# A change to a kernel

A Trainium2 kernel in raw Bass. Each change is traced through the code before it is run; then its result is given, and at the end why.

## The inputs

From the reference program:

~~~python
kernel_name = 'mk_xattn_ffn_d2_seqx_r4_353de1'
~~~

The reference program's inputs, by name, type and shape:

~~~text
x: float32 [8, 256, 512]
ctx_2048: float32 [8, 256, 512]
L0_xattn_theta_w: float32 [128, 256]
L0_xattn_theta_b: float32 [128]
L0_xattn_phi_w: float32 [128, 256]
L0_xattn_phi_b: float32 [128]
L0_xattn_g_w: float32 [128, 256]
L0_xattn_g_b: float32 [128]
L0_xattn_ln_gamma: float32 [128, 512]
L0_xattn_ln_beta: float32 [128, 512]
L0_xattn_out_w: float32 [256, 128]
L0_xattn_out_b: float32 [256]
L0_ffn_w_gating: float32 [2, 512, 2048]
L0_ffn_w_linear: float32 [2048, 512]
L1_xattn_gamma: float32 []
L1_ffn_gate_w: float32 [8, 512]
L1_ffn_gate_b: float32 [8]
L1_ffn_bias: float32 [8]
L1_ffn_w1: float32 [8, 352, 512]
L1_ffn_b1: float32 [8, 352]
L1_ffn_w2: float32 [8, 512, 352]
L1_ffn_b2: float32 [8, 512]
~~~

## The kernel

This version passes the check below. Parts that the changes do not touch are left out, as marked.

~~~python
import math
from contextlib import ExitStack
from dataclasses import dataclass
import concourse.bass as bass
from concourse import mybir
F32 = mybir.dt.float32
BF16 = mybir.dt.bfloat16
F8 = mybir.dt.float8e4
U32 = mybir.dt.uint32
ALU = mybir.AluOpType
ACT = mybir.ActivationFunctionType
AX = mybir.AxisListType
P = 128
EPS = 1e-5
# ... lines 15 to 20 stand in the diff
        return
    eng.wait_ge(sem, value)
def wait_apart(eng, *counts):
    for sem, value in counts:
        wait(eng, sem, value)
    eng.nop(nofuse=True)
class Room:
    def __init__(self, *areas):
        self.areas, self.at = areas, [0] * len(areas)
    def take(self, shape, dt=F32):
        count = math.prod(shape[1:])
        words = -(-count * (2 if dt == BF16 else 4) // 32) * 8
        k = next(k for k, area in enumerate(self.areas) if self.at[k] + words <= area.shape[1])
        at = self.at[k]
        self.at[k] += words
        view = self.areas[k][:, at:at + words]
        view = (view.bitcast(dt) if dt != F32 else view)[:, 0:count]
        if len(shape) == 3:
            return view.rearrange("p (a b) -> p a b", a=shape[1])
        if len(shape) == 4:
            return view.rearrange("p (a b c) -> p a b c", a=shape[1], b=shape[2])
        return view
@dataclass
class LastBatch:
    batches: int
    tensor: object
    output: object
    stored: object
    scalar: object
    vector: object
    gpsimd: object
class Banks:
    def __init__(self, nc, st, D):
        def ps(name, shape):
            return st.enter_context(nc.psum_tensor("ps_" + name, shape, F32))
        self.R = [ps(f"r{k}", [P, D]) for k in range(2)]
        self.A = ps("a", [P, 2, D])
        self.ST = [ps(f"st{k}", [P, D]) for k in range(2)]
        self.PV, self.SM = ps("pv", [P, D]), ps("sm", [P, D])
def latent_attention(nc, block, banks, G, late, early, X, ident_b, ones_f, mean_f, neg_half, x_in, ctx_in, w, load_ffn, fill, constants, const_ok, B, S, D, L, st):
    DC = S // P
    TC = D // P
    if True:
        def sb(name, shape, dt=F32):
            return early.take(shape, dt)
        def kept(name, shape, dt=F32):
            return late.take(shape, dt)
        def sem(name):
            return st.enter_context(nc.semaphore("l0_" + name))
        wt = sb("wt", [P, 3, DC, L])
        ctxb = [sb(f"ctx{k}", [P, DC, D]) for k in range(2)]
        wth, wtl = sb("wth", [P, 2, DC, L], BF16), sb("wtl", [P, 2, DC, L], BF16)
        xln = sb("xln", [P, DC, D])
        xh = [sb(f"xh{k}", [P, DC, D], BF16) for k in range(2)]
        xl = [sb(f"xl{k}", [P, DC, D], BF16) for k in range(2)]
        st6 = sb("st6", [P, DC, 6])
        mv = sb("mv", [P, DC, 2])
        veps = sb("veps", [P, DC])
        rstd = sb("rstd", [P, DC])
        theta_h, theta_l = sb("theta_h", [L, D], BF16), sb("theta_l", [L, D], BF16)
        phi_h, phi_l = sb("phi_h", [L, D], BF16), sb("phi_l", [L, D], BF16)
        gx = sb("gx", [P, TC, L])
        pt = sb("pt", [P, TC, D])
        psa = sb("psa", [P, D])
        psb = sb("psb", [P, D])
        negm = sb("negm", [P, TC])
        mhl = sb("mhl", [P, TC, 2], BF16)
        mrow = sb("mrow", [P, D], BF16)
        ones_b = sb("ones_b", [P, P], BF16)
        ln_s, r0, sr, rs = (sb(n, [L, D]) for n in ("ln_s", "recip", "sr", "rs"))
        wo = kept("wo", [L, S])
        bias = kept("bias", [P, 5])
        gamma = kept("gamma", [L, D])
        beta = kept("beta", [L, D])
        tx, txb, h = kept("tx", [L, D]), kept("txb", [L, D]), kept("h", [L, D])
        tst = kept("tst", [L, 6])
        tmv = kept("tmv", [L, 2])
        dev = kept("dev", [L, 2])
        trs = kept("trs", [L, 1])
        mu = kept("mu", [L, 1])
        R, ST, PV, SM = banks.R, banks.ST, banks.PV, banks.SM
        A = [banks.A[:, k, :] for k in range(2)]
        x_ok = [sem(f"x{k}") for k in range(3)]
        theta_in, out_in, norm_in, ones_ok, wo_in = (sem(n) for n in ("theta_in", "out_in", "norm_in", "ones_ok", "wo_in"))
        w_in = [sem("phi_in"), sem("g_in")]
        ctx_ok = [sem("ctx_ok0"), sem("ctx_ok1")]
        ctx_first = sem("ctx_first")
        stat_ok, aggr_ok, rstd_ok, ln_ok, ctx_added = sem("stat"), sem("aggr"), sem("rstd"), sem("ln"), sem("ctxadd")
        wth_ok, wtl_ok, xh_ok, xl_ok = sem("wth"), sem("wtl"), sem("xh"), sem("xl")
        theta_ps, phi_ps, g_ps, g_ok = (sem(n) for n in ("thps", "phps", "gps", "gok"))
        high_ok, low_ok = sem("high"), sem("low")
        ln_s_ok, r0_ok, sr_ok = sem("ln_s"), sem("r0"), sem("sr")
        a_ps, max_ok, mhi_ok, mlo_ok, mrow_ps, mrow_ok = (sem(n) for n in ("aps", "max", "mhi", "mlo", "mrps", "mrok"))
        st_ps, exp_ok, half_sum, row_sum, pv_ps, sum_ps = (sem(n) for n in ("stps", "exp", "hsum", "rsum", "pvps", "sumps"))
        recip_ok, tx_ok, txb_ok, tstat_ok, taggr_ok, mean_ps = (sem(n) for n in ("rec", "tx", "txb", "tstat", "taggr", "meanps"))
        dev_ok, var_ps, trs_ok = (sem(n) for n in ("dev", "varps", "trs"))
        var_ok, veps_ok = sem("var"), sem("veps")
        t1_ok, bet_ok, h_ok, out_ps, res_ok = (sem(n) for n in ("t1", "bet", "h", "outps", "res"))
        def steps(eng, step):
            step(0, 0, 0, True, False, False, True)
            step(1, 1, 0, True, True, False, True)
            with eng.Fori(1, B // 2 - 1) as pair:
                step(pair * 2, 0, pair, True, True, True, True)
                step(pair * 2 + 1, 1, pair, True, True, True, True)
            step(B - 2, 0, B // 2 - 1, True, True, True, True)
            step(B - 1, 1, B // 2 - 1, True, True, True, False)
        @block.sync
        def _(sp):
            for c in range(DC):
                sp.dma_start(X[:, c, :], x_in[:, c, :]).then_inc(x_ok[0], 16)
            sp.dma_start(wt[:, 0], w["theta_w"].rearrange("(c p) l -> p c l", p=P)).then_inc(theta_in, 16)
            def load(i, par):
                wait(sp, theta_ps, i - 1)
                wait(sp, ctx_added, i - 1)
                sp.dma_start(ctxb[par][:, :, :], ctx_in[:, bass.ds(i * DC, DC), :]).then_inc(ctx_ok[par], 16)
                if not isinstance(i, int) or i:
                    fill(sp, (i - 1) * FILL, FILL)
            assert DC == 2
            for c, loaded in enumerate((ctx_first, ctx_ok[0])):
                sp.dma_start(ctxb[0][:, c, :], ctx_in[:, c, :]).then_inc(loaded, 16)
            for k, name in ((1, "phi_w"), (2, "g_w")):
                sp.dma_start(wt[:, k], w[name].rearrange("(c p) l -> p c l", p=P)).then_inc(w_in[k - 1], 16)
            sp.dma_start(X[:, DC:2 * DC, :], x_in[:, DC:2 * DC, :]).then_inc(x_ok[1], 16)
            sp.dma_start(gamma[:, :], w["ln_gamma"]).then_inc(norm_in, 16)
            sp.dma_start(beta[:, :], w["ln_beta"]).then_inc(norm_in, 16)
            sp.wait_ge(const_ok, 7)
            load(1, 1)
            sp.dma_start(X[:, 2 * DC:B * DC, :], x_in[:, 2 * DC:B * DC, :]).then_inc(x_ok[2], 16)
            with sp.Fori(1, B // 2) as pair:
                load(pair * 2, 0)
                load(pair * 2 + 1, 1)
        def mean_of(pe, n):
            pe.wait_ge(taggr_ok, n)
            pe.wait_ge(sr_ok, n)
            pe.matmul(SM[:, 0:1], mean_f[:, :], tmv[:, 0:1], start=True, stop=True).then_inc(mean_ps, 1)
        def values_of(pe, i, c):
            pe.wait_ge(exp_ok, TC * i - TC + c + 1)
            if c == 0:
                pe.wait_ge(g_ok, i)
                wait(pe, tx_ok, i - 1)
            mm = pe.matmul(PV[:, :], gx[:, c, :], pt[:, c, :], start=c == 0, stop=c == TC - 1)
            if c == TC - 1:
                mm.then_inc(pv_ps, 1)
        def sums_of(pe, i):
            pe.wait_ge(row_sum, i)
            pe.matmul(SM[:, :], ones_f[:, :], psa[:, :], start=True, stop=True).then_inc(sum_ps, 1)
        def variance_of(pe, n):
            pe.wait_ge(dev_ok, 3 * n)
            pe.matmul(SM[:, 1:2], mean_f[:, :], dev[:, 1:2], start=True, stop=True).then_inc(var_ps, 1)
        def out_of(pe, n, banks):
            pe.wait_ge(wo_in, 16)
            pe.wait_ge(h_ok, n)
            for o in range(2):
                wait(pe, res_ok, 2 * n - 2)
                pe.matmul(banks[o][:, :], wo[:, o * P:(o + 1) * P], h[:, :], start=True, stop=True).then_inc(out_ps, 1)
        @block.tensor
        def _(pe):
            def chunk_of_a(i, j):
                wait(pe, max_ok, TC * i + j - 1)
                pe.matmul(A[j % 2][:, :], theta_h[:, j * P:(j + 1) * P], phi_h[:, :], start=True, stop=True).then_inc(a_ps, 1)
            def chunk_of_g(par, s):
                k = 0
                for c in range(DC):
                    for xp, wp in ((xh, wth), (xh, wtl), (xl, wth)):
                        mm = pe.matmul(R[0][:, s * P:(s + 1) * P], xp[par][:, c, s * P:(s + 1) * P], wp[:, 1, c, :],
                                       start=k == 0, stop=k == 3 * DC - 1)
                        k += 1
                return mm
            def scores(i, c):
                wait(pe, exp_ok, TC * i + c - 1)
                cols = slice(c * P, (c + 1) * P)
                pe.matmul(ST[c % 2][:, :], phi_h[:, cols], theta_h[:, :], start=True, stop=False)
                pe.matmul(ST[c % 2][:, :], phi_h[:, cols], theta_l[:, :], start=False, stop=False)
                pe.matmul(ST[c % 2][:, :], phi_l[:, cols], theta_h[:, :], start=False, stop=False)
                if c == 0:
                    pe.wait_ge(mrow_ok, i + 1)
                pe.matmul(ST[c % 2][:, :], ones_b[:, :], mrow[:, :], start=False, stop=True).then_inc(st_ps, 1)
            def step(i, par, half, now, back, back2, more):
                first = isinstance(i, int) and i == 0
                if first:
                    pe.wait_ge(ctx_first, 16)
                else:
                    pe.wait_ge(ctx_ok[par], 16 * half + 16)
                wait(pe, g_ok, i)
                for c in range(DC):
                    if first and c:
                        pe.wait_ge(ctx_ok[par], 16)
                    mm = pe.matmul(R[0][:, :], wt[:, 0, c, :], ctxb[par][:, c, :], start=c == 0, stop=c == DC - 1)
                mm.then_inc(theta_ps, 1)
                if first:
                    pe.wait_ge(wtl_ok, 1)
                pe.wait_ge(xh_ok, i + 1)
                wait(pe, mrow_ok, i)
                k = 0
                for wp, xp in ((wth, xh), (wtl, xh), (wth, xl)):
                    if xp is xl:
                        pe.wait_ge(xl_ok, i + 1)
                    for c in range(DC):
                        mm = pe.matmul(R[1][:, :], wp[:, 0, c, :], xp[par][:, c, :], start=k == 0, stop=k == 3 * DC - 1)
                        k += 1
                mm.then_inc(phi_ps, 1)
                if back:
                    values_of(pe, i, 0)
                if back2:
                    mean_of(pe, i - 1)
                pe.wait_ge(high_ok, 2 * i + 2)
                wait(pe, res_ok, 2 * i - 4)
                chunk_of_a(i, 0)
                chunk_of_a(i, 1)
                if back:
                    values_of(pe, i, 1)
                if first:
                    pe.wait_ge(wtl_ok, 2)
                pe.wait_ge(low_ok, 2 * i + 1)
                for j in range(2, TC):
                    chunk_of_g(par, j - 2)
                    chunk_of_a(i, j)
                for s in range(TC - 2, TC):
                    mm = chunk_of_g(par, s)
                mm.then_inc(g_ps, 1)
                if back:
                    values_of(pe, i, 2)
                    values_of(pe, i, 3)
                if back2:
                    variance_of(pe, i - 1)
                pe.wait_ge(low_ok, 2 * i + 2)
                pe.wait_ge(mlo_ok, i + 1)
                for j in range(TC):
                    mm = pe.matmul(R[1][0:2, j * P:(j + 1) * P], mhl[:, j, :], ident_b[:, :], start=True, stop=True)
                mm.then_inc(mrow_ps, 1)
                if back:
                    wait(pe, var_ok, i - 1)
                    sums_of(pe, i)
                for c in range(TC):
                    scores(i, c)
                if back2:
                    pe.wait_ge(max_ok, TC * i + TC)
                    if more:
                        out_of(pe, i - 1, A)
                    else:
# ... lines 261 to 266 stand in the diff
            steps(pe, step)
            for c in range(TC):
                values_of(pe, B, c)
            pe.wait_ge(var_ok, B - 2)
            sums_of(pe, B)
            pe.wait_ge(res_ok, 2 * B - 4)
        def last_tensor(pe, m):
            if m == 1:
                pe.wait_ge(sr_ok, B)
                mean_of(pe, B - 1)
            if m == 4:
                variance_of(pe, B - 1)
            if m == 8:
                pe.wait_ge(G.xt_ok, 2)
                out_of(pe, B - 1, A)
            if m == 11:
                mean_of(pe, B)
            if m == 13:
                variance_of(pe, B)
        def output_of_last(pe):
            out_of(pe, B, R)
        def last_stored(pe):
            pe.wait_ge(res_ok, 2 * B)
        def relu(act, n):
            act.wait_ge(bet_ok, n)
            wait(act, out_ps, 2 * n - 2)
            act.activation(h[:, :], txb[:, :], ACT.Relu).then_inc(h_ok, 1)
        def biased(act, i):
            act.wait_ge(tx_ok, i)
            wait(act, h_ok, i - 1)
            act.activation(txb[:, :], tx[:, :], ACT.Identity, bias=bias[:, 2:3]).then_inc(txb_ok, 1)
        @block.scalar
        def _(act):
            act.preload_act_table_set("natural_log_exp_and_others")
            for k, name in enumerate(("theta_b", "phi_b", "g_b")):
                act.dma_start(bias[:, k:k + 1], w[name]).then_inc(out_in, 16)
            act.dma_start(bias[:, 3:5], w["out_b"]).then_inc(out_in, 16)
            act.wait_ge(x_ok[0], 16 * DC)
            act.dma_start(wo[:, :], w["out_w"]).then_inc(wo_in, 16)
            def high_x(i, par):
                act.wait_ge(ln_ok, 2 * i + 2)
                wait(act, phi_ps, i - 1)
                wait(act, g_ps, i - 1)
                act.activation(xh[par][:, :, :], xln[:, :, :], ACT.Copy).then_inc(xh_ok, 1)
            high_x(0, 0)
            act.wait_ge(out_in, 64)
            act.wait_ge(ones_ok, 3)
            def step(i, par, half, now, back, back2, more):
                act.wait_ge(theta_ps, i + 1)
                wait(act, st_ps, TC * i)
                act.activation(theta_h[:, :], R[0][:, :], ACT.Identity, bias=bias[:, 0:1]).then_inc(high_ok, 1)
                act.wait_ge(phi_ps, i + 1)
                act.activation(phi_h[:, :], R[1][:, :], ACT.Identity, bias=bias[:, 1:2]).then_inc(high_ok, 1)
                act.wait_ge(g_ps, i + 1)
                wait(act, pv_ps, i)
                act.activation(gx[:, :, :], R[0][:, :], ACT.Copy).then_inc(g_ok, 1)
                act.wait_ge(mrow_ps, i + 1)
                act.activation(mrow[0:2, :], R[1][0:2, :], ACT.Copy).then_inc(mrow_ok, 1)
                if back:
                    act.wait_ge(sum_ps, i)
                    act.activation(ln_s[:, :], SM[:, :], ACT.Ln).then_inc(ln_s_ok, 1)
                wait(act, row_sum, i)
                for c in range(TC):
                    act.wait_ge(st_ps, TC * i + c + 1)
                    act.activation(pt[:, c, :], ST[c % 2][:, :], ACT.Exp).then_inc(exp_ok, 1)
                    if c == 0 and back:
                        act.wait_ge(ln_s_ok, i)
                        wait(act, recip_ok, i - 1)
                        act.activation(r0[:, :], ln_s[:, :], ACT.Exp, scale=-1.0).then_inc(r0_ok, 1)
                    if c == 1 and back2:
                        relu(act, i - 1)
                if more:
                    high_x(i + 1, 1 - par)
                else:
                    G.spread(act, 0)
                if back:
                    biased(act, i)
            steps(act, step)
            act.wait_ge(sum_ps, B)
            act.activation(ln_s[:, :], SM[:, :], ACT.Ln).then_inc(ln_s_ok, 1)
            act.wait_ge(ln_s_ok, B)
            act.wait_ge(recip_ok, B - 1)
            act.activation(r0[:, :], ln_s[:, :], ACT.Exp, scale=-1.0).then_inc(r0_ok, 1)
        def last_scalar(act, m):
            if m == 7:
                relu(act, B - 1)
                biased(act, B)
            if m == G.HC:
                relu(act, B)
        def deviations(dve, n):
            dve.wait_ge(mean_ps, n)
            dve.tensor_copy(mu[:, :], SM[:, 0:1]).then_inc(dev_ok, 1)
            dve.wait_ge(dev_ok, 3 * n - 2)
            dve.tensor_tensor(dev[:, 0:1], tmv[:, 0:1], mu[:, :], ALU.subtract).then_inc(dev_ok, 1)
            dve.wait_ge(dev_ok, 3 * n - 1)
            dve.scalar_tensor_tensor(out=dev[:, 1:2], in0=dev[:, 0:1], scalar=dev[:, 0:1], in1=tmv[:, 1:2],
                                     op0=ALU.mult, op1=ALU.add).then_inc(dev_ok, 1)
        def variance(dve, n):
            dve.wait_ge(var_ps, n)
            dve.tensor_scalar(dev[:, 0:1], SM[:, 1:2], EPS, None, ALU.add).then_inc(var_ok, 1)
        def scaled(dve, n):
            dve.wait_ge(norm_in, 32)
            dve.wait_ge(dev_ok, 3 * n - 2)
            dve.scalar_tensor_tensor(out=txb[:, :], in0=txb[:, :], scalar=mu[:, 0:1], in1=gamma[:, :],
                                     op0=ALU.subtract, op1=ALU.mult).then_inc(t1_ok, 1)
        def shifted(dve, n):
            dve.wait_ge(trs_ok, n)
            dve.wait_ge(t1_ok, n)
            dve.scalar_tensor_tensor(out=txb[:, :], in0=txb[:, :], scalar=trs[:, 0:1], in1=beta[:, :],
                                     op0=ALU.mult, op1=ALU.add).then_inc(bet_ok, 1)
        def normalized(dve, i):
            dve.wait_ge(r0_ok, i)
            dve.tensor_tensor(sr[:, :], SM[:, :], r0[:, :], ALU.mult).then_inc(sr_ok, 1)
            dve.wait_ge(sr_ok, i)
            dve.scalar_tensor_tensor(out=rs[:, :], in0=sr[:, :], scalar=2.0, in1=r0[:, :],
                                     op0=ALU.subtract, op1=ALU.mult).then_inc(recip_ok, 1)
            dve.wait_ge(recip_ok, i)
            dve.wait_ge(pv_ps, i)
            wait(dve, txb_ok, i - 1)
            dve.scalar_tensor_tensor(out=tx[:, :], in0=PV[:, :], scalar=-1.0, in1=rs[:, :],
                                     op0=ALU.mult, op1=ALU.mult).then_inc(tx_ok, 1)
        def added(dve, n, banks):
            for o in range(2):
                dve.wait_ge(out_ps, 2 * n - 1 + o)
                dve.wait_ge(ctx_added, n)
                xo = X[:, bass.ds((n - 1) * DC + o, 1), :]
                dve.scalar_tensor_tensor(out=xo, in0=banks[o][:, :], scalar=bias[:, 3 + o:4 + o], in1=xo,
                                         op0=ALU.add, op1=ALU.add).then_inc(res_ok, 1)
        def spread_of(dve, i):
            dve.wait_ge(txb_ok, i)
# ... lines 397 to 400 left out
        def _(dve):
            dve.memset(ones_b[:, :], 1.0).then_inc(ones_ok, 1)
# ... lines 403 to 427 left out
            normal_rows(0)
            low_x(0, 0)
            dve.wait_ge(out_in, 64)
            def low_part(i, n, high, low):
                dve.wait_ge(high_ok, 2 * i + 1 + n)
                dve.scalar_tensor_tensor(out=low[:, :], in0=R[n][:, :], scalar=bias[:, n:n + 1], in1=high[:, :],
                                         op0=ALU.add, op1=ALU.subtract).then_inc(low_ok, 1)
            def step(i, par, half, now, back, back2, more):
                sooner = isinstance(i, int) and i == B - 2
                if sooner:
                    dve.wait_ge(res_ok, G.G)
                wait(dve, st_ps, TC * i)
                low_part(i, 0, theta_h, theta_l)
                wait(dve, mlo_ok, i)
                for j in range(TC):
                    dve.wait_ge(a_ps, TC * i + j + 1)
                    dve.tensor_reduce(negm[:, j:j + 1], A[j % 2][:, :], AX.X, ALU.max, negate=True).then_inc(max_ok, 1)
                    if sooner and j == 1:
                        G.statistics(dve, X, 0, 0)
                dve.wait_ge(max_ok, TC * i + TC)
                wait(dve, mrow_ps, i)
                dve.tensor_copy(mhl[:, :, 0], negm[:, :]).then_inc(mhi_ok, 1)
                dve.wait_ge(mhi_ok, i + 1)
                dve.tensor_tensor(mhl[:, :, 1], negm[:, :], mhl[:, :, 0], ALU.subtract).then_inc(mlo_ok, 1)
                if back2:
                    deviations(dve, i - 1)
                low_part(i, 1, phi_h, phi_l)
                if back2:
                    scaled(dve, i - 1)
                    variance(dve, i - 1)
                if more:
                    statistics(i + 1)
                else:
                    G.normal_rows(dve, X, 0, range(G.G))
                    G.widen(dve, 0)
                if sooner:
                    G.statistics(dve, X, 0, 1)
                if back2:
                    shifted(dve, i - 1)
                if more:
                    normal_rows(i + 1)
                if back:
                    normalized(dve, i)
                if sooner:
                    G.statistics(dve, X, 0, 2)
                if more:
                    low_x(i + 1, 1 - par)
                if back2:
                    added(dve, i - 1, A if more else R)
                if back:
                    spread_of(dve, i)
                if sooner:
                    G.statistics(dve, X, 0, 3)
                    G.aggregate(dve, 0)
            steps(dve, step)
            normalized(dve, B)
        def last_vector(dve, m):
            if m == 2:
                deviations(dve, B - 1)
            if m == 4:
                scaled(dve, B - 1)
                variance(dve, B - 1)
            if m == 5:
                shifted(dve, B - 1)
            if m == 8:
                spread_of(dve, B)
            if m == 9:
                added(dve, B - 1, A)
            if m == 11:
                deviations(dve, B)
            if m == 13:
                scaled(dve, B)
                variance(dve, B)
            if m == 14:
                shifted(dve, B)
            if m == G.HC:
                added(dve, B, R)
        def root_of(pool, n):
            pool.wait_ge(var_ok, n)
            pool.tensor_tensor(trs[:, :], dev[:, 0:1], neg_half[:, 0:1], ALU.pow).then_inc(trs_ok, 1)
        @block.gpsimd
        def _(pool):
            constants(pool)
            pool.memset(mrow[:, :], 0.0).then_inc(ones_ok, 2)
            def row_rstd(i):
                pool.wait_ge(veps_ok, i + 1)
                wait(pool, ln_ok, 2 * i)
                pool.tensor_tensor(rstd[:, :], veps[:, :], neg_half[:, 0:DC], ALU.pow).then_inc(rstd_ok, 1)
            row_rstd(0)
            for k in range(2):
                pool.wait_ge(w_in[k], 16)
                pool.tensor_copy(wth[:, k, :, :], wt[:, 1 + k, :, :]).then_inc(wth_ok, 1)
                pool.wait_ge(wth_ok, k + 1)
                pool.tensor_tensor(wtl[:, k, :, :], wt[:, 1 + k, :, :], wth[:, k, :, :], ALU.subtract).then_inc(wtl_ok, 1)
            def step(i, par, half, now, back, back2, more):
                if back:
                    pool.wait_ge(exp_ok, TC * i)
                    wait(pool, sum_ps, i - 1)
                    pool.tensor_tensor(psa[:, :], pt[:, 0, :], pt[:, 1, :], ALU.add).then_inc(half_sum, 1)
                    pool.tensor_tensor(psb[:, :], pt[:, 2, :], pt[:, 3, :], ALU.add).then_inc(half_sum, 1)
                    pool.wait_ge(half_sum, 2 * i)
                    pool.tensor_tensor(psa[:, :], psa[:, :], psb[:, :], ALU.add).then_inc(row_sum, 1)
                if isinstance(i, int) and i == 0:
                    pool.wait_ge(ctx_first, 16)
                pool.wait_ge(ctx_ok[par], 16 * half + 16)
                pool.wait_ge(ln_ok, 2 * i + 2)
                xi = X[:, bass.ds(i * DC, DC), :]
                pool.tensor_tensor(xi, xi, ctxb[par][:, :, :], ALU.add).then_inc(ctx_added, 1)
                if not more:
                    G.power(pool, 0)
                if back2:
                    root_of(pool, i - 1)
                if more:
                    row_rstd(i + 1)
                if isinstance(i, int) and i == 1:
                    load_ffn(pool)
            steps(pool, step)
            for k, part in enumerate((psa, psb)):
                pool.wait_ge(exp_ok, TC * (B - 1) + 2 * k + 2)
                pool.wait_ge(sum_ps, B - 1)
                pool.tensor_tensor(part[:, :], pt[:, 2 * k, :], pt[:, 2 * k + 1, :], ALU.add).then_inc(half_sum, 1)
            pool.wait_ge(half_sum, 2 * B)
            pool.tensor_tensor(psa[:, :], psa[:, :], psb[:, :], ALU.add).then_inc(row_sum, 1)
        def last_gpsimd(pool, n):
            root_of(pool, n)
    return LastBatch(B, last_tensor, output_of_last, last_stored, last_scalar, last_vector, last_gpsimd)
class ExpertWeights:
    def __init__(self, sb, D, H, E):
        self.FC, self.HC, self.H, self.E, self.D = D // P, -(-H // P), H, E, D
        self.full = (self.HC - 1) * D
        self.rest = H - (self.HC - 1) * P + 1
        self.w1 = [sb(f"w1{n}", [P, E, self.FC * H], BF16) for n in ("h", "l")]
        self.w2 = [sb(f"w2{n}", [P, E, self.HC * D], BF16) for n in ("h", "l")]
class GroupOperands:
    G = 4
    def __init__(self, nc, st, banks, xb, ident_b, neg_half, D, HC):
        G, FC = self.G, D // P
        def sb(name, shape, dt=F32):
            return st.enter_context(nc.sbuf_tensor("f0_" + name, shape, dt))
        def sem(name):
            return st.enter_context(nc.semaphore("f0_" + name))
        self.HC, self.ident_b, self.neg_half = HC, ident_b, neg_half
        self.st6 = sb("st6", [P, G, 6])
        self.mv = sb("mv", [P, G, 2])
        self.veps = sb("veps", [P, G])
        self.rstd = sb("rstd", [P, G])
        self.x8 = sb("x8", [P, G, D], F8)
        self.xb = xb
        self.xt8 = sb("xt8", [P, FC, G * P], F8)
        self.TP = [banks.A[:, k, :].bitcast(BF16).rearrange("p (f t) -> p f t", f=2) for k in range(2)]
        self.stat_ok, self.aggr_ok, self.veps_ok, self.rstd_ok, self.x8_ok, self.xb_ok = (
            sem(n) for n in ("stat", "aggr", "veps", "rstd", "x8", "xb"))
        self.turned_ps, self.xt_ok, self.up_ps = sem("turned"), sem("xt"), sem("ups")
    def statistics(self, dve, X, g, r):
        wait(dve, self.aggr_ok, g * self.G)
        dve.bn_stats(self.st6[:, r, :], X[:, bass.ds(g * self.G + r, 1), :]).then_inc(self.stat_ok, 1)
    def aggregate(self, dve, g):
        for r in range(self.G):
            dve.wait_ge(self.stat_ok, g * self.G + r + 1)
            dve.bn_aggr(self.mv[:, r, :], self.st6[:, r, :]).then_inc(self.aggr_ok, 1)
        dve.wait_ge(self.aggr_ok, g * self.G + self.G)
        dve.tensor_scalar(self.veps[:, :], self.mv[:, :, 1], EPS, None, ALU.add).then_inc(self.veps_ok, 1)
    def normal_rows(self, dve, X, g, rows):
        dve.wait_ge(self.rstd_ok, g + 1)
        wait(dve, self.xb_ok, g)
        for r in rows:
            dve.tensor_scalar(self.x8[:, r, :], X[:, bass.ds(g * self.G + r, 1), :], self.mv[:, r, 0:1], self.rstd[:, r:r + 1],
# ... lines 595 to 617 left out
def gated_ffn(nc, block, banks, ops, last, st, X, wg8, wl8, w8_ok, fill, fill_spare, F, ctx_in, ident_f, neg_half, EW, w1, w2, w2b, D, HID, NT):
# ... lines 619 to 623 left out
    if True:
        def sb(name, shape, dt=F32):
            return st.enter_context(nc.sbuf_tensor("f0_" + name, shape, dt))
        def sem(name):
            return st.enter_context(nc.semaphore("f0_" + name))
# ... lines 629 to 636 left out
        TPF, GP, UP, YP = banks.A, banks.ST, banks.R, [banks.PV, banks.SM]
# ... lines 638 to 641 left out
        def _(sp):
# ... lines 643 to 658 left out
            F.place_rows(sp, F.stack, F.mrow, F.row_in)
# ... lines 660 to 714 left out
        def _(act):
            def group(g, more):
# ... lines 717 to 732 left out
                for r in range(G):
                    if not more and r == G - 1:
                        act.wait_ge(F.rows_ps, 1)
                        act.activation(F.mrow[:, :], TPF[0:F.HU * F.TC, 0, 0:P], ACT.Copy).then_inc(F.mrow_ok, 1)
# ... lines 737 to 832 left out
class FirstUnit:
    def __init__(self, nc, st, D, DH):
        HU, TC = P // DH, D // P
        def sb(name, shape, dt=F32):
            return st.enter_context(nc.sbuf_tensor("h_" + name, shape, dt))
        def sem(name):
            return st.enter_context(nc.semaphore("h_" + name))
        self.HU, self.TC, self.DH, self.M0 = HU, TC, DH, 3 * DH
# ... lines 841 to 847 left out
        self.mrow = sb("mrow", [HU * TC, P], BF16)
# ... lines 849 to 851 left out
        self.a_ps, self.max_ok, self.rows_ps, self.mrow_ok = (sem(n) for n in ("aps", "max", "rows", "mrow"))
# ... lines 853 to 861 left out
    def place_rows(self, sp, stack, mrow, row_in):
        sp.dma_start(stack[self.M0:self.M0 + 1, 1, :, :].rearrange("o h (j t) -> o (h j) t", t=P), mrow[:, :]).then_inc(row_in, 16)
# ... lines 864 to 914 left out
        def sem(name):
            return st.enter_context(nc.semaphore("ex_" + name))
# ... lines 917 to 1011 left out
        before = pool.value_load(self.R.ready[0:1, i:i + 1], min_val=16, max_val=16 * self.TILES) if i >= 3 else None
# ... lines 1013 to 1029 left out
def head_attention(nc, spent, F, T, X, R, ident_f, ones_f, neg_half, ctx_in, ctxt_in, gamma_in, b1, gate_w, gate_b, gate_bias, slots_x, cleared, out, out_rows, copied, EW, ident_b, D, DH, E, TILES):
    HU = P // DH
    TC = D // P
# ... lines 1033 to 1074 left out
    with st:
# ... lines 1076 to 1079 left out
        def sem(name):
            return st.enter_context(nc.semaphore("l1_" + name))
# ... lines 1082 to 1087 left out
        mrow = [F.mrow, sb("mrow1", [HU * TC, P], BF16)]
# ... lines 1089 to 1100 left out
        which, which_f = sb("which", [P, 4, 8], U32), sb("which_f", [P, NU, 2])
# ... lines 1102 to 1105 left out
        before, ones_b = sb("before", [P, P], BF16), sb("ones_b", [P, P], BF16)
# ... lines 1107 to 1163 left out
        def _(sp):
            sp.sem_clear(spent)
            sp.dma_start(gam[:, :], gamma_in.to_broadcast([P, 1])).then_inc(gam_ok, 16)
# ... lines 1167 to 1175 left out
            def place_rows(u):
                sp.wait_ge(b_ok, done("rows", u))
                F.place_rows(sp, stack[u % 2], mrow[u % 2], row_in[u % 2])
# ... lines 1179 to 1188 left out
            sp.dma_start(gb[:, 0, :], gate_b.to_broadcast([P, E])).then_inc(w_in, 16)
            sp.dma_start(gb[:, 1, :], gate_bias.to_broadcast([P, E])).then_inc(w_in, 16)
            for u in range(NU):
# ... lines 1192 to 1195 left out
                if u == NU - 1:
# ... lines 1197 to 1199 left out
                    sp.dma_start(T.b1s[:, :, :], b1.to_broadcast([P, E * H]).rearrange("p (e h) -> p e h", e=E)).then_inc(T.b1_in, 16)
# ... lines 1201 to 1221 left out
        def _(pe):
# ... lines 1223 to 1243 left out
            def rank(n, t):
# ... lines 1245 to 1247 left out
                mm = pe.matmul(B[t % 2][:, COUNTS:COUNTS + N * E], ones_b[:, :], both[:, 0:N, :], start=False, stop=N == 1)
                for d in range(1, N):
                    for side in (RANKS, COUNTS):
                        mm = pe.matmul(B[t % 2][:, side + d * E:side + N * E], ones_b[:, :], both[:, 0:N - d, :],
# ... lines 1252 to 1363 left out
        def _(act):
            def rows_out(u, t):
                wait(act, row_in[u % 2], 16 * (u // 2))
                return act.activation(mrow[u % 2][:, :], B[t % 2][0:HU * TC, 0:P], ACT.Copy)
# ... lines 1368 to 1488 left out
        def _(dve):
# ... lines 1490 to 1520 left out
            def across(ap, shape):
                return ap.to_broadcast(shape)
# ... lines 1523 to 1768 left out
        def _(pool):
# ... lines 1770 to 1824 left out
            pool.memset(ones_b[:, :], 1.0).then_inc(const_ok, 1)
# ... lines 1826 to 1834 left out
            pool.affine_select(out=before[:, :], in_=ones_b[:, :], compare_op=ALU.is_gt, fill=0.0, base=0,
# ... lines 1836 to 1888 left out
def program(nc, t, out):
# ... lines 1890 to 1892 left out
    with ExitStack() as st:
# ... lines 1894 to 1940 left out
        def fill(sp, first, tiles):
            part = slots_x[bass.ds(first * P, tiles * P), :].rearrange("(i p) d -> p i d", p=P)
            sp.dma_start(part, empty[:, 0:1, :].to_broadcast(part.shape)).then_inc(cleared, 16)
        def fill_spare(sp):
            part = slots_x[E * CAP:SLOTS, :].rearrange("(i p) d -> p i d", p=P)
            for k in range(2):
                of_kind = part[:, k:SPARE:2, :]
                sp.dma_start(of_kind, empty[:, 1 - k:2 - k, :].to_broadcast(of_kind.shape)).then_inc(cleared, 16)
# ... lines 1949 to 2004 left out
~~~

## The check

Each version is built for the chip and then run in the instruction-level simulator with its race detector on. The run must end, and the outputs must be finite and agree with the reference within bounds. A version can fail by a data race, a semaphore race, a deadlock, NaN or inf, wrong values, a read of memory that it has not written, or a refusal by the build. The simulator fills memory that was never written with NaN and refuses most reads of bytes that still belong to an earlier tile. The race detector takes semaphore waits and drains, with what follows from them, as order. Queue order serves between TensorE's matmuls and transposes, except in the row-tile case below; on another engine it does not order a compute instruction's write after an earlier compute instruction's read, whatever the distance. It also counts as data races, when nothing orders them, two engines on one PSUM bank and 32-partition quadrant, reads included; two matmuls from different row tiles of one tiling mode into one bank and quadrant; and two Pool instructions in which different Q7 cores both read or both write the same 16 partitions, the cores being counted from each operand's start partition. A wait on an engine's compute instruction covers its earlier compute instructions. Most reads of SBUF or PSUM bytes last written under another tensor's name are refused, padding included.

## Change 1, to the kernel above

~~~diff
--- before.py
+++ after.py
@@ -15,6 +15,7 @@
 NB = 8
 FILL = 8
 REST = 9
+WARM = 14
 CLEARS = 16 * (NB - 1 + NB + 2)
 def wait(eng, sem, value):
     if isinstance(value, int) and value <= 0:
@@ -261,6 +262,10 @@
                         G.turn(pe, 0)
                         pe.wait_ge(g_ok, B)
                         out_of(pe, i - 1, R)
+            pe.wait_ge(ones_ok, 1)
+            wide_ones = ones_b[:, None, :].to_broadcast([P, TC, P])
+            for k in range(WARM):
+                pe.matmul(ST[k % 2][:, :], ones_b[:, :], wide_ones, start=True, stop=True)
             pe.wait_ge(const_ok, 7)
             pe.wait_ge(theta_in, 16)
             pe.wait_ge(ones_ok, 3)
~~~

### Trace

1. Hunk one adds the constant `WARM = 14`. Hunk two touches the head of the tensor stream. It adds `pe.wait_ge(ones_ok, 1)`, the view `wide_ones` over `ones_b`, and 14 matmuls into `ST[0]` and `ST[1]`, ahead of the old waits on `const_ok` 7, `theta_in` 16 and `ones_ok` 3. The touched items are the semaphore `ones_ok`, the SBUF view `ones_b` and two PSUM banks.

2. Shapes. `TC = D // P`, and `A`, two halves of D, is used as two separate PSUM targets, with four chunks in `step` (`values_of` 0 to 3), so D = 512 and TC = 4. `ones_b[:, None, :].to_broadcast([P, TC, P])` is 4 x 128 = 512 moving columns over 128 partitions. `ST[k % 2][:, :]` is 512 fp32 = 2 KiB, exactly one bank. The stationary operand is 128 x 128 bf16, and both operands are bf16 in SBUF. A moving operand with a free shape unlike its output already occurs: `both[:, 0:N, :]` feeds a flat column slice in `rank`. A repeated source with step 0 is only a read. Legal on these lines.

3. PSUM use. Trips k = 0, 1, 13 write ST[0], ST[1], ST[1]; every one has `start=True, stop=True`, so nothing accumulates across them. Does leftover data or do leftover bits disturb the first scores? `scores(0, 0)` begins with `start=True` on `ST[0]`, and `scores(0, 1)` does so on `ST[1]`. The Trainium skill's PSUM page says that such a first matmul clears the bits of the bank and overwrites. These are TensorE writes on full-array tiles, and queue order serves between them. Closed.

4. Other engines on these banks. The first reader is `act.activation(pt[:, c, :], ST[c % 2][:, :], ACT.Exp)` after `act.wait_ge(st_ps, TC * i + c + 1)`, at i = 0, c = 0 the value 1. That increment sits on a later PE matmul, and a wait on it covers the earlier PE instructions, the 14 included. `GP = banks.ST` is the later gated layer's use, far behind. No bank conflict here.

5. Who writes `ones_b`? The vector stream opens with `dve.memset(ones_b[:, :], 1.0).then_inc(ones_ok, 1)`. The name in latent attention is the one taken from `early`; the `ones_b` of the head layer is another tensor. The full [P, P] is covered, so no unwritten byte is read once this memset has completed.

6. Who else increments `ones_ok`? The gpsimd stream has `constants(pool)` and then `pool.memset(mrow[:, :], 0.0).then_inc(ones_ok, 2)`. The printed total is 1 + 2 = 3. The old waits, `pe.wait_ge(ones_ok, 3)` and `act.wait_ge(ones_ok, 3)`, need both increments: neither 1 nor 2 alone reaches 3. Those are sound in either order.

7. Now the new wait at 1. Order A: DVE first, value 0 to 1, the wait passes, and `ones_b` is ready. Order B: Pool first, value 0 to 2, the wait passes with `ones_b` possibly still being written. Is there an order between the two memsets? The DVE one is the first line of its stream and waits on nothing. The Pool one follows `constants(pool)`, whose body is left out; the printed lines show no Pool wait on a DVE event before it. The engines run unsynchronised, so nothing printed excludes order B. The wait can be met by different increments, one of which says nothing about `ones_b`.

8. Does simulated timing hide it? The DVE memset very likely finishes first in time, since Pool must write its constants beforehand. Values would then be right, and the warm results are discarded anyway. The race detector, however, takes waits as order and objects to a wait that either of two unordered increments can satisfy. A likely moment does not close this.

9. Deadlock check: the value climbs to 3 whatever the order, and neither memset depends on PE in the printed lines. `wait_ge` at 1 is always met. The rest of the PE stream is unchanged behind the block, and the added time only delays it. No hang.

10. Weighing. Operand shapes, bank use, accumulation and progress all close. What remains is `pe.wait_ge(ones_ok, 1)` with a DVE increment of 1 and a Pool increment of 2 on the same semaphore, unordered. It is met at the wait itself, ahead of the unordered read of `ones_b` that follows from it as a data race. The forecast is a semaphore race at that wait; a data race on `ones_b` is the second candidate.

Verdict before the run: it fails with a semaphore race (chance of passing: 10 in 100).

### Result

The version failed with a semaphore race.

~~~text
SemaphoreRace: Pool (I-1599) increments semaphore 138:l0_ones_ok from 1 to 3 and is not ordered after PE (I-118)'s wait for it >= 1, which can be met by DVE (I-1050) (incremented it to 1) and also by this update: on hardware the wait may pass after either.
~~~

## Trying a fix

Step 7 found this: Pool (I-1599) is the `mrow` memset adding 2, DVE (I-1050) the `ones_b` memset adding 1, PE (I-118) the new wait. This repair orders Pool's increment after DVE's; a Pool wait does so, needing no new semaphore and keeping the early PE start.

~~~diff
--- before.py
+++ after.py
@@ -514,4 +514,5 @@
         def _(pool):
             constants(pool)
+            pool.wait_ge(ones_ok, 1)
             pool.memset(mrow[:, :], 0.0).then_inc(ones_ok, 2)
             def row_rstd(i):
~~~

Pool now adds 2 only after the DVE increment has arrived, so the PE wait at 1 always implies a finished `ones_b`; an increment ordered after the counted one is safe. The DVE memset opens its stream and waits on nothing, so no cycle arises, and the total stays 3. The new Pool wait is itself met by DVE alone. A hidden fault on the `ST` banks in left-out lines is the remaining, small risk. Chance of passing: 92 in 100.

The patched version passed the check.

The run confirms that ordering Pool's increment after DVE's removes the report, and that no fault on the `ST` banks was hidden behind it; the patched version was not run on a chip. The patch cures the fault at its source. It gives up any overlap of Pool's `mrow` memset, and the Pool work behind it, with DVE's `ones_b` memset. A semaphore of its own for the `mrow` memset, waited on by its users, is another place to mend.

## Why change 1 failed

A wait for at least a count is sound only if an increment that it did not count, and that could meet it in place of one that it counted, is ordered after the wait, or after the increments that it counted. Pool's increment was ordered after neither PE's wait at 1 nor DVE's increment. Before the change the same increments were safe, because PE and ACT waited for 3, which needs both.

On a chip the early pass would let the warm matmuls read a half-written `ones_b`. Their results are discarded: `scores` restarts both ST banks with `start=True`, which overwrites by the Trainium skill's PSUM page, and the failing version's wait for 3 guards the later reads. So only the checker objects.

The trace in hindsight. Steps 6 and 7 decided it. Step 10 forecasts the right fault and the message does name that wait, but "It is met at the wait itself" misplaces the point of report. The message is raised at Pool's increment "from 1 to 3", after DVE had brought the value to 1. The "second candidate" there, a data race on `ones_b`, was not reported; it needs Pool's increment first (not run), and in the patched version that order is excluded, since Pool waits for DVE's increment before adding its own. The result bears out step 8's guess that DVE came first, and settles step 7's doubt, which rested on the left-out body of `constants(pool)`: it gives no order that satisfies the checker.

To carry over. When a new wait uses a lower threshold on a semaphore that several engines increment, check whether different increments, or different sets of them, can reach it in the permitted orders. A wait for the full sum can be sound where a partial one is ambiguous.
